# Four-layer graph neural network over 64 graphs of 256 nodes

A Trainium2 kernel in raw Bass, and a series of changes to it. Each change is traced through the code, then its result is given.

The kernel keeps the node features of all 64 graphs in `keep["x"]` and handles the graphs in 16 groups of four, with `prepare` first loading the weights and folding the third-layer ones. `layers01` computes the first two layers: each engine runs its own `Fori(0, GROUPS)` loop, and the sync queue loads `adj` for the four graphs of a group. Tensor transposes and multiplies into the PSUM tensors `ps_pair`, `ps_gate` and `ps_work`; Scalar evaluates functions and copies results out, Vector does elementwise work and Pool takes powers and some products. Only semaphores order the engines, with thresholds such as `g + 1` for a count raised once per group and `done + (b + 1)` for one raised once per graph. `layer2` and `layer3` follow the same scheme with their own buffers and semaphores.

## The inputs

The reference program's inputs, by name, type and shape:

~~~text
x: float32 [64, 256, 128]
adj: float32 [64, 256, 256]
L0_gnn_W: float32 [128, 128]
L0_gnn_b: float32 [128]
L1_gnn_att_w: float32 [256]
L1_gnn_att_b: float32 []
L2_gnn_W1: float32 [256, 128]
L2_gnn_b1: float32 [128]
L2_gnn_g1: float32 [128]
L2_gnn_be1: float32 [128]
L2_gnn_W2: float32 [256, 128]
L2_gnn_b2: float32 [128]
L2_gnn_g2: float32 [128]
L2_gnn_be2: float32 [128]
L3_gnn_ws0: float32 [128, 128]
L3_gnn_bs0: float32 [128]
L3_gnn_wd0: float32 [128, 128]
L3_gnn_bd0: float32 [128]
L3_gnn_wn0: float32 [128, 128]
L3_gnn_bn0: float32 [128]
L3_gnn_wu0: float32 [384, 128]
L3_gnn_bu0: float32 [128]
L3_gnn_ws1: float32 [128, 128]
L3_gnn_bs1: float32 [128]
L3_gnn_wd1: float32 [128, 128]
L3_gnn_bd1: float32 [128]
L3_gnn_wn1: float32 [128, 128]
L3_gnn_bn1: float32 [128]
L3_gnn_wu1: float32 [384, 128]
L3_gnn_bu1: float32 [128]
L3_gnn_ws2: float32 [256, 128]
L3_gnn_bs2: float32 [128]
L3_gnn_wd2: float32 [256, 128]
L3_gnn_bd2: float32 [128]
L3_gnn_wn2: float32 [256, 128]
L3_gnn_bn2: float32 [128]
L3_gnn_wu2: float32 [384, 128]
L3_gnn_bu2: float32 [128]
L3_gnn_ws3: float32 [384, 128]
L3_gnn_bs3: float32 [128]
L3_gnn_wd3: float32 [384, 128]
L3_gnn_bd3: float32 [128]
L3_gnn_wn3: float32 [384, 128]
L3_gnn_bn3: float32 [128]
L3_gnn_wu3: float32 [384, 128]
L3_gnn_bu3: float32 [128]
~~~

## The kernel

This version passes the check below. Parts that the changes do not touch are left out, as marked.

~~~python
from contextlib import ExitStack
import concourse.bass as bass
from concourse import mybir
P = 128
ALU = mybir.AluOpType
ACT = mybir.ActivationFunctionType
AX = mybir.AxisListType
F32 = mybir.dt.float32
BF16 = mybir.dt.bfloat16
I32 = mybir.dt.int32
U32 = mybir.dt.uint32
B, N, D = 64, 256, 128
NB = N // P
GB = 4
GROUPS = B // GB
LN_EPS = 1e-5
L3_IN = (1, 1, 2, 3)
L3_ORDER = ((0,), (1,), (2, 1), (3, 1, 0))
class Scope:
    def __init__(self, nc, stack, prefix):
        self.nc, self.stack, self.prefix = nc, stack, prefix
    def sb(self, name, shape, dtype=F32):
        return self.stack.enter_context(self.nc.sbuf_tensor(self.prefix + name, shape, dtype))
    def psum(self, name, shape, dtype=F32):
        return self.stack.enter_context(self.nc.psum_tensor(self.prefix + name, shape, dtype))
    def sem(self, name):
        return self.stack.enter_context(self.nc.semaphore(self.prefix + name))
def prepare(nc, w, keep):
    with ExitStack() as stack:
# ... lines 30 to 45 left out
        def wide(l, kt):
            return sum(L3_IN[:l]) + kt
        @block.sync
        def _(sp):
            n = 0
            def load(dst, src):
                sp.dma_start(dst, src).then_inc(loaded, 16)
            for i, (l, k, t) in enumerate(tiles):
                if t == 0:
                    src = w[f"L3_gnn_w{kinds[k]}{l}"].rearrange("(t p) d -> p t d", p=P)
                    load(raw[:, i:i + L3_IN[l], :], src)
                    n += 1
            for l in range(4):
                load(wu[:, l], w[f"L3_gnn_wu{l}"].rearrange("(t p) d -> p t d", p=P))
                for c, name in enumerate(("bs", "bd", "bn", "bu")):
                    load(bcol[:, l, c:c + 1], w[f"L3_gnn_{name}{l}"].rearrange("(p a) -> p a", a=1))
                n += 5
            for name, dst in keep["broadcast"].items():
                load(dst[:], w[name].partition_broadcast(P))
                n += 1
            load(keep["W0"][:], w["L0_gnn_W"])
            for c in range(2):
                load(keep["att2"][:, c:c + 1], w["L1_gnn_att_w"][c * D:(c + 1) * D].rearrange("(p a) -> p a", a=1))
            load(keep["attb"][:], w["L1_gnn_att_b"].partition_broadcast(P))
            load(keep["W1"][:], w["L2_gnn_W1"].rearrange("(t p) d -> p t d", p=P))
            load(keep["W2"][:], w["L2_gnn_W2"].rearrange("(t p) d -> p t d", p=P))
            n += 6
            for g in range(GROUPS):
                load(keep["x"][:, g * GB:(g + 1) * GB],
                     w["x"][g * GB:(g + 1) * GB].rearrange("b (k p) d -> p b k d", p=P))
                n += 1
            sp.wait_ge(loaded, 16 * n)
            sp.sem_inc(stored, 1)
            sp.sem_inc(keep["ready"], 1)
        ident, ones, neg_half = keep["ident"], keep["ones"], keep["neg_half"]
        @block.gpsimd
        def _(pool):
            nc.gpsimd.memset(ident[:], 0.0).then_inc(consts, 1)
            pool.wait_ge(consts, 1)
            nc.gpsimd.affine_select(out=ident[:], in_=ident[:], compare_op=ALU.not_equal, fill=1.0, base=0,
                                    pattern=[[-1, P]], channel_multiplier=1).then_inc(consts, 1)
            nc.gpsimd.memset(ones[:], 1.0).then_inc(consts, 1)
            nc.gpsimd.memset(neg_half[:], -0.5).then_inc(consts, 1)
        @block.tensor
        def _(pe):
            pe.wait_ge(stored, 1)
            pe.wait_ge(consts, 4)
            for i, (l, k, t) in enumerate(tiles):
                if i >= 2:
                    pe.wait_ge(copied, i - 1)
                nc.tensor.transpose(ps_turn[i % 2][:, 0:P], raw[:, i, :], ident[:]).then_inc(turned, 1)
                pe.wait_ge(copied, i + 1)
                if i >= 2:
                    pe.wait_ge(kept, i - 1)
                nc.tensor.matmul(ps_fold[i % 2][:, 0:P], rawT[:, i % 2, :], wu[:, l, third[kinds[k]], :],
                                 start=True, stop=True).then_inc(folded, 1)
            pe.wait_ge(widened, 8)
            for l in range(4):
                if l >= 2:
                    pe.wait_ge(biased, l - 1)
                bank = ps_bias[l % 2]
                nc.tensor.matmul(bank[:, 0:D], bwide[:, 2 * l, :], wu[:, l, 0, :], start=True, stop=True)
                nc.tensor.matmul(bank[:, D:2 * D], bwide[:, 2 * l + 1, :], wu[:, l, 2, :], start=True, stop=True)
                nc.tensor.matmul(bank[:, 2 * D:2 * D + 1], wu[:, l, 1, :], bcol[:, l, 2:3],
                                 start=True, stop=True).then_inc(folded, 1)
        @block.scalar
        def _(act):
            for i in range(len(tiles)):
                act.wait_ge(turned, i + 1)
                if i >= 2:
                    act.wait_ge(folded, i - 1)
                nc.scalar.activation(rawT[:, i % 2, :], ps_turn[i % 2][:, 0:P], ACT.Copy).then_inc(copied, 1)
        @block.vector
        def _(dve):
            dve.wait_ge(stored, 1)
            dve.wait_ge(consts, 4)
            for l in range(4):
                for c in range(2):
                    nc.vector.tensor_scalar(bwide[:, 2 * l + c, :], ones[:], bcol[:, l, c:c + 1], None,
                                            ALU.mult).then_inc(widened, 1)
            for i, (l, k, t) in enumerate(tiles):
                dve.wait_ge(folded, i + 1)
                kt = wide(l, t)
                dst = keep["l3_wn"][:, kt, :] if kinds[k] == "n" else keep["l3_wsd"][:, kt, (k == 1) * D:(k == 1) * D + D]
                nc.vector.tensor_copy(dst, ps_fold[i % 2][:, 0:P]).then_inc(kept, 1)
            for l in range(4):
                dve.wait_ge(folded, len(tiles) + l + 1)
                nc.vector.tensor_copy(keep["l3_bsd"][:, l, :], ps_bias[l % 2][:, 0:2 * D])
                nc.vector.tensor_tensor(keep["l3_c"][:, l:l + 1], ps_bias[l % 2][:, 2 * D:2 * D + 1], bcol[:, l, 3:4],
                                        ALU.add).then_inc(biased, 1)
MIN_NORM = 1e-15
MAX_TANH = 1.0 - 1e-7
L0_EPS = 1e-6
def layers01(nc, w, keep):
    with ExitStack() as stack:
# ... lines 141 to 155 left out
        sumT = s.sb("sumT", [P, GB, N])
        z0 = s.sb("z0", [P, units, D])
        z0_low = s.sb("z0_low", [P, units, D])
        h = s.sb("h", [P, units, D + 1])
        hT = s.sb("hT", [P, GB, N])
        hT_m2 = s.sb("hT_m2", [P, GB, N])
        cols = s.sb("cols", [P, units, 16])
        rows = s.sb("rows", [4, GB, 4, N])
        pair = s.sb("pair", [P, GB, 2, NB * N])
        diff = s.sb("diff", [P, GB, NB * N])
        total = s.sb("total", [P, GB, NB * N])
        gate = s.sb("gate", [P, GB, NB * N])
        tangent = s.sb("tangent", [P, units, D])
        half = s.sb("half", [P, units])
        small = {n: s.sb("s_" + n, [P, units]) for n in (
            "p", "pc", "pn", "rpn", "u", "ln_a", "ln_b", "at", "scale", "one_p", "lam", "dot", "alpha", "kb", "ka",
            "norm2", "norm2c", "norm1", "rlam", "targ", "th", "rnorm", "f", "f2", "y2", "hu", "hu2", "xy2", "num",
            "py2", "den", "denc", "rden", "ch", "cu0", "cu", "b1")}
        names = ("consts", "degree_ready", "eps_ready", "norm_ready", "var_ready", "rstd_ready", "hn_ready", "adj_turned", "adjT_kept",
                 "sum_made", "sum_kept", "out_made", "z0_low_ready", "exp_ready", "x_ready", "var1_ready", "rstd1_ready",
                 "h_ready", "h_turned", "hT_kept", "hT_m2_kept", "lr_made", "pc_ready", "pn_ready", "rpn_ready", "u_ready",
                 "lns_ready", "cols_ready", "cols_turned", "rows_kept", "pair_made", "gate_made", "pair_clamped", "ln_ready",
                 "diff_ready", "total_ready", "s_ready", "coef_ready", "u_clipped", "artanh_ready", "sigmoid_ready",
                 "gated", "c_ready", "s_made", "norm2_ready", "norm1_ready", "targ_ready", "th_ready", "group_done",
                 "abs_step", "out_used")
        sem = {n: s.sem(n) for n in names}
        adj_in = [s.sem(f"adj_in{b}") for b in range(GB)]
        ps_pair = [s.psum(f"ps_pair{i}", [P, 2, NB * N]) for i in range(2)]
        ps_gate = [s.psum(f"ps_gate{i}", [P, NB * N]) for i in range(2)]
        ps_work = [s.psum(f"ps_work{i}", [P, NB * N]) for i in range(2)]
        ps_s = ps_work + ps_gate
        block = stack.enter_context(nc.Block())
        def of(b):
            return slice(b * NB, (b + 1) * NB)
        @block.sync
        def _(sp):
            with sp.Fori(0, GROUPS) as g:
                done = sp.snap(g * GB)
                for b in range(GB):
                    sp.dma_start(adj[:, of(b)], w["adj"][bass.ds(done + b, 1)].rearrange(
                        "b (k p) j -> p (b k) j", p=P)).then_inc(adj_in[b], 16)
                group, graphs = sp.snap(g + 1), sp.snap(done + GB)
                sp.wait_ge(sem["degree_ready"], group)
                sp.wait_ge(sem["adj_turned"], graphs)
                sp.sem_inc(keep["held"], 1)
        @block.gpsimd
        def _(pool):
            nc.gpsimd.memset(half[:], 0.5)
            nc.gpsimd.memset(cols[:], 0.0)
            pool.drain()
            for c in (1, 3, 4, 9, 14):
                nc.gpsimd.memset(cols[:, :, c:c + 1], 1.0)
            pool.drain().then_inc(sem["consts"], 1)
            minus_half = keep["neg_half"][:, 0:units]
            with pool.Fori(0, GROUPS) as g:
                done = pool.snap(g * GB)
                pool.wait_ge(sem["var_ready"], g + 1)
                nc.gpsimd.tensor_tensor(rstd[:], var[:], minus_half, ALU.pow).then_inc(sem["rstd_ready"], 1)
                pool.wait_ge(sem["eps_ready"], g + 1)
                nc.gpsimd.tensor_tensor(norm[:], degree_eps[:], minus_half, ALU.pow).then_inc(sem["norm_ready"], 1)
                pool.wait_ge(sem["var1_ready"], g + 1)
                nc.gpsimd.tensor_tensor(rstd[:], var[:], minus_half, ALU.pow).then_inc(sem["rstd1_ready"], 1)
                pool.wait_ge(sem["pc_ready"], g + 1)
                nc.gpsimd.tensor_tensor(small["pn"][:], small["pc"][:], half[:], ALU.pow).then_inc(sem["pn_ready"], 1)
                nc.gpsimd.tensor_tensor(small["rpn"][:], small["pc"][:], minus_half, ALU.pow).then_inc(sem["rpn_ready"], 1)
                for b in range(GB):
                    pool.wait_ge(sem["ln_ready"], done + (b + 1))
                    nc.gpsimd.tensor_tensor(total[:, b], pair[:, b, 0], pair[:, b, 1], ALU.add).then_inc(sem["total_ready"], 1)
                for b in range(GB):
                    pool.wait_ge(sem["sigmoid_ready"], done + (b + 1))
                    nc.gpsimd.tensor_tensor(gate[:, b], gate[:, b], adjT[:, b].rearrange("p k n -> p (k n)"),
                                            ALU.mult).then_inc(sem["gated"], 1)
                pool.wait_ge(sem["norm2_ready"], g + 1)
                nc.gpsimd.tensor_tensor(small["norm1"][:], small["norm2c"][:], half[:], ALU.pow).then_inc(sem["norm1_ready"], 1)
        @block.scalar
        def _(act):
            with act.Fori(0, GROUPS) as g:
                done = act.snap(g * GB)
                for b in range(GB):
                    act.wait_ge(adj_in[b], g * 16 + 16)
                    for k in range(NB):
                        u = b * NB + k
                        if u >= 2:
                            act.wait_ge(sem["abs_step"], g * units + (u - 1))
                        nc.scalar.activation(junk[:, u % 2], adj[:, u], ACT.Abs,
                                             accum_out=degree[:, u:u + 1]).then_inc(sem["abs_step"], 1)
                act.wait_ge(sem["abs_step"], g * units + units)
                act.sem_inc(sem["degree_ready"], 1)
                for b in range(GB):
                    act.wait_ge(sem["adj_turned"], done + (b + 1))
                    nc.scalar.activation(adjT[:, b].rearrange("p k n -> p (k n)"), ps_pair[b // 2][:, b % 2], ACT.Copy)\
                        .then_inc(sem["adjT_kept"], 1)
                for b in range(GB):
                    act.wait_ge(sem["sum_made"], done + (b + 1))
                    nc.scalar.activation(sumT[:, b], ps_work[b % 2][:, 0:N], ACT.Copy).then_inc(sem["sum_kept"], 1)
                for b in range(GB):
                    act.wait_ge(sem["z0_low_ready"], done + (b + 1))
                    nc.scalar.activation(z0_low[:, of(b)], z0_low[:, of(b)], ACT.Exp).then_inc(sem["exp_ready"], 1)
                for b in range(GB):
                    act.wait_ge(sem["h_turned"], done + (b + 1))
                    nc.scalar.activation(hT[:, b], ps_work[b % 2][:, 0:N], ACT.Copy).then_inc(sem["hT_kept"], 1)
                act.wait_ge(sem["u_ready"], g + 1)
                nc.scalar.activation(small["ln_a"][:], small["u"][:], ACT.Ln, bias=1.0)
                nc.scalar.activation(small["ln_b"][:], small["u"][:], ACT.Ln, bias=1.0, scale=-1.0).then_inc(sem["lns_ready"], 1)
                for b in range(GB):
                    act.wait_ge(sem["cols_turned"], done + (b + 1))
                    nc.scalar.activation(rows[:, b], ps_pair[b % 2][0:4].rearrange("p a (c n) -> p (a c) n", c=2),
                                         ACT.Copy).then_inc(sem["rows_kept"], 1)
                for b in range(GB):
                    act.wait_ge(sem["pair_clamped"], done + (b + 1))
                    nc.scalar.activation(pair[:, b], pair[:, b], ACT.Ln).then_inc(sem["ln_ready"], 1)
                for b in range(GB):
                    act.wait_ge(sem["diff_ready"], done + (b + 1))
                    nc.scalar.activation(diff[:, b], diff[:, b], ACT.Exp, scale=0.5).then_inc(sem["s_ready"], 1)
                    act.wait_ge(sem["total_ready"], done + (b + 1))
                    nc.scalar.activation(total[:, b], total[:, b], ACT.Exp, scale=-0.5).then_inc(sem["coef_ready"], 1)
                for b in range(GB):
                    act.wait_ge(sem["u_clipped"], done + (b + 1))
                    act.wait_ge(sem["total_ready"], done + (b + 1))
                    nc.scalar.activation(pair[:, b, 0], diff[:, b], ACT.Ln, bias=1.0)
                    nc.scalar.activation(pair[:, b, 1], diff[:, b], ACT.Ln, bias=1.0, scale=-1.0)\
                        .then_inc(sem["artanh_ready"], 1)
                for b in range(GB):
                    act.wait_ge(sem["gate_made"], done + (b + 1))
                    nc.scalar.activation(gate[:, b], ps_s[b][:], ACT.Sigmoid).then_inc(sem["sigmoid_ready"], 1)
                act.wait_ge(sem["targ_ready"], g + 1)
                nc.scalar.activation(small["th"][:], small["targ"][:], ACT.Tanh).then_inc(sem["th_ready"], 1)
        @block.tensor
        def _(pe):
            pe.wait_ge(sem["consts"], 1)
            with pe.Fori(0, GROUPS) as g:
                done = pe.snap(g * GB)
                for b in range(GB):
                    pe.wait_ge(adj_in[b], g * 16 + 16)
                    for ki in range(NB):
                        for kj in range(NB):
                            ins = nc.tensor.transpose(ps_pair[b // 2][:, b % 2, kj * N + ki * P:kj * N + (ki + 1) * P],
                                                      adj[:, b * NB + ki, kj * P:(kj + 1) * P], ident[:])
                    ins.then_inc(sem["adj_turned"], 1)
                for b in range(GB):
                    pe.wait_ge(sem["adjT_kept"], done + (b + 1))
                    pe.wait_ge(sem["hn_ready"], done + (b + 1))
                    if b >= 2:
                        pe.wait_ge(sem["sum_kept"], done + (b - 1))
                    for k in range(NB):
                        ins = nc.tensor.matmul(ps_work[b % 2][:, 0:N], hn[:, b * NB + k], adjT[:, b, k],
                                               start=k == 0, stop=k == NB - 1)
                    ins.then_inc(sem["sum_made"], 1)
                for b in range(GB):
                    pe.wait_ge(sem["sum_kept"], done + (b + 1))
                    for k in range(NB):
                        ins = nc.tensor.matmul(ps_pair[b // 2][:, b % 2, k * P:(k + 1) * P],
                                               sumT[:, b, k * P:(k + 1) * P], keep["W0"][:], start=True, stop=True)
                    ins.then_inc(sem["out_made"], 1)
                pe.wait_ge(sem["sum_kept"], done + GB)
                for b in range(GB):
                    pe.wait_ge(sem["h_ready"], done + (b + 1))
                    if b >= 2:
                        pe.wait_ge(sem["hT_kept"], done + (b - 1))
                    for k in range(NB):
                        ins = nc.tensor.transpose(ps_work[b % 2][:, k * P:(k + 1) * P], h[:, b * NB + k, 0:D], ident[:])
                    ins.then_inc(sem["h_turned"], 1)
                for b in range(GB):
                    pe.wait_ge(sem["hT_kept"], done + (b + 1))
                    for k in range(NB):
                        u = b * NB + k
                        ins = nc.tensor.matmul(ps_gate[0][:, 2 * u:2 * u + 2], hT[:, b, k * P:(k + 1) * P],
                                               keep["att2"][:], start=True, stop=True)
                ins.then_inc(sem["lr_made"], 1)
                pe.wait_ge(sem["cols_ready"], g + 1)
                pe.wait_ge(sem["hT_m2_kept"], done + GB)
                def turn_cols(b):
                    for q in range(4):
                        for k in range(NB):
                            ins = nc.tensor.transpose(ps_pair[b % 2][0:4, q // 2, (q % 2) * N + k * P:(q % 2) * N + (k + 1) * P],
                                                      cols[:, b * NB + k, 4 * q:4 * q + 4], ident[:])
                    ins.then_inc(sem["cols_turned"], 1)
                turn_cols(0)
                turn_cols(1)
                for b in range(GB):
                    pe.wait_ge(sem["rows_kept"], done + (b + 1))
                    for kj in range(NB):
                        left = rows[:, b, 0, kj * P:(kj + 1) * P]
                        for q in range(2):
                            out = ps_pair[b % 2][:, q, kj * N:(kj + 1) * N]
                            nc.tensor.matmul(out, hT_m2[:, b, kj * P:(kj + 1) * P], hT[:, b], start=True, stop=False)
                            ins = nc.tensor.matmul(out, left, rows[:, b, 1 + q], start=False, stop=True)
                    ins.then_inc(sem["pair_made"], 1)
                    for kj in range(NB):
                        ins = nc.tensor.matmul(ps_s[b][:, kj * N:(kj + 1) * N], rows[:, b, 0, kj * P:(kj + 1) * P],
                                               rows[:, b, 3], start=True, stop=True)
                    ins.then_inc(sem["gate_made"], 1)
                    if b + 2 < GB:
                        pe.wait_ge(sem["pair_clamped"], done + (b + 1))
                        turn_cols(b + 2)
                pe.wait_ge(sem["sigmoid_ready"], done + GB)
                for b in range(GB):
                    pe.wait_ge(sem["c_ready"], done + (b + 1))
                    for ki in range(NB):
                        for kj in range(NB):
                            ins = nc.tensor.matmul(ps_s[b][:, ki * (D + 1):(ki + 1) * (D + 1)],
                                                   pair[:, b, 0, kj * N + ki * P:kj * N + (ki + 1) * P],
                                                   h[:, b * NB + kj], start=kj == 0, stop=kj == NB - 1)
                    ins.then_inc(sem["s_made"], 1)
                pe.wait_ge(sem["group_done"], g + 1)
                pe.sem_inc(keep["held"], 1)
        @block.vector
        def _(dve):
            v = nc.vector
            dve.wait_ge(sem["consts"], 1)
            sm = {n: t[:] for n, t in small.items()}
            def layernorm_sums(xg, then):
                for u in range(units):
                    v.bn_stats(stats[:, u], xg[:, u])
                dve.drain()
                for u in range(units):
                    v.bn_aggr(mv[:, u], stats[:, u])
                dve.drain()
                v.tensor_scalar(var[:], mv[:, :, 1], LN_EPS, None, ALU.add).then_inc(then, 1)
            with dve.Fori(0, GROUPS) as g:
                done = dve.snap(g * GB)
                xg = x[:, bass.ds(done, GB)].rearrange("p b k d -> p (b k) d")
                layernorm_sums(xg, sem["var_ready"])
                dve.wait_ge(sem["degree_ready"], g + 1)
                v.tensor_scalar(degree_eps[:], degree[:], L0_EPS, None, ALU.add).then_inc(sem["eps_ready"], 1)
                dve.wait_ge(sem["rstd_ready"], g + 1)
                for u in range(units):
                    v.tensor_scalar(normed[:, u], xg[:, u], mv[:, u, 0:1], rstd[:, u:u + 1], ALU.subtract, ALU.mult)
                dve.drain()
                dve.wait_ge(sem["norm_ready"], g + 1)
                for b in range(GB):
                    for u in range(b * NB, (b + 1) * NB):
                        ins = v.tensor_scalar(hn[:, u], normed[:, u], 0.0, norm[:, u:u + 1], ALU.max, ALU.mult)
                    ins.then_inc(sem["hn_ready"], 1)
                for b in range(GB):
                    dve.wait_ge(sem["out_made"], done + (b + 1))
                    for k in range(NB):
                        u = b * NB + k
                        v.scalar_tensor_tensor(z0[:, u], ps_pair[b // 2][:, b % 2, k * P:(k + 1) * P],
                                               norm[:, u:u + 1], bc["L0_gnn_b"][:], ALU.mult, ALU.add)
                dve.drain()
                for b in range(GB):
                    v.tensor_scalar(z0_low[:, of(b)], z0[:, of(b)], 0.0, None, ALU.min).then_inc(sem["z0_low_ready"], 1)
                v.scalar_tensor_tensor(normed[:], z0[:], 0.0, xg, ALU.max, ALU.add)
                dve.drain()
                for b in range(GB):
                    dve.wait_ge(sem["exp_ready"], done + (b + 1))
                    v.scalar_tensor_tensor(xg[:, of(b)], z0_low[:, of(b)], -1.0, normed[:, of(b)], ALU.add, ALU.add)\
                        .then_inc(sem["x_ready"], 1)
                dve.wait_ge(sem["x_ready"], done + GB)
                dve.sem_inc(keep["held"], 1)
                layernorm_sums(xg, sem["var1_ready"])
                dve.wait_ge(sem["rstd1_ready"], g + 1)
                for u in range(units):
                    v.tensor_scalar(normed[:, u], xg[:, u], mv[:, u, 0:1], rstd[:, u:u + 1], ALU.subtract, ALU.mult)
                dve.drain()
                for b in range(GB):
                    v.tensor_scalar(h[:, of(b), 0:D], normed[:, of(b)], 0.0, None, ALU.max).then_inc(sem["h_ready"], 1)
                for u in range(units):
                    v.scalar_tensor_tensor(hn[:, u], normed[:, u], 0.0, normed[:, u], ALU.max, ALU.mult,
                                           accum_out=small["p"][:, u:u + 1])
                dve.drain()
                v.tensor_scalar(sm["pc"], sm["p"], MIN_NORM, None, ALU.max).then_inc(sem["pc_ready"], 1)
# ... lines 419 to 424 left out
                for b in range(GB):
                    dve.wait_ge(sem["hT_kept"], done + (b + 1))
                    v.tensor_scalar(hT_m2[:, b], hT[:, b], -2.0, None, ALU.mult).then_inc(sem["hT_m2_kept"], 1)
                dve.wait_ge(sem["pn_ready"], g + 1)
                v.tensor_scalar(sm["u"], sm["pn"], MAX_TANH, None, ALU.min).then_inc(sem["u_ready"], 1)
# ... lines 430 to 435 left out
                dve.wait_ge(sem["lr_made"], g + 1)
                lr = ps_gate[0][:, 0:2 * units].rearrange("p (u c) -> p u c", c=2)
                v.tensor_tensor(cols[:, :, 15], lr[:, :, 0], sm["scale"], ALU.mult)
                v.tensor_tensor(sm["at"], lr[:, :, 1], sm["scale"], ALU.mult)
# ... lines 440 to 442 left out
                for b in range(GB):
                    dve.wait_ge(sem["pair_made"], done + (b + 1))
                    v.tensor_scalar(pair[:, b], ps_pair[b % 2][:], MIN_NORM, None, ALU.max).then_inc(sem["pair_clamped"], 1)
                for b in range(GB):
                    dve.wait_ge(sem["ln_ready"], done + (b + 1))
# ... lines 448 to 459 left out
                for b in range(GB):
                    dve.wait_ge(sem["gated"], done + (b + 1))
                    v.tensor_tensor(pair[:, b, 0], total[:, b], gate[:, b], ALU.mult).then_inc(sem["c_ready"], 1)
                for b in range(GB):
                    dve.wait_ge(sem["s_made"], done + (b + 1))
                    for k in range(NB):
                        u = b * NB + k
                        v.scalar_tensor_tensor(hn[:, u], ps_s[b][:, k * (D + 1):k * (D + 1) + D], 1.0, h[:, u, 0:D],
                                               ALU.mult, ALU.mult, accum_out=small["dot"][:, u:u + 1])
                dve.drain()
                for b in range(GB):
                    v.scalar_tensor_tensor(small["alpha"][:, of(b)], small["dot"][:, of(b)], -2.0,
                                           ps_s[b][:, 0:NB * (D + 1)].rearrange("p (k d) -> p k d", k=NB)[:, :, D],
                                           ALU.mult, ALU.add)
                v.tensor_tensor(sm["kb"], sm["lam"], sm["b1"], ALU.mult)
# ... lines 475 to 483 left out
                for u in range(units):
                    b, k = divmod(u, NB)
                    v.scalar_tensor_tensor(tangent[:, u], ps_s[b][:, k * (D + 1):k * (D + 1) + D], small["kb"][:, u:u + 1],
                                           hn[:, u], ALU.mult, ALU.subtract)
                dve.drain()
# ... lines 489 to 526 left out
                dve.wait_ge(sem["group_done"], g + 1)
                dve.sem_inc(keep["held"], 1)
SLOTS = N + 8
CHUNKS = -(-SLOTS // P)
UNITS = GB * NB
HALF = UNITS // 2
LOWEST = -3.4028235e38
def layer2(nc, w, keep):
    with ExitStack() as stack:
# ... lines 536 to 562 left out
        h = s.sb("h", [P, UNITS, D])
        hT = s.sb("hT", [P, GB, N])
        m = s.sb("m", [P, UNITS, 2, D])
        parts = s.sb("parts", [P, UNITS, 3, 2 * D], BF16)
# ... lines 567 to 592 left out
        def wide(t):
            return t[:].rearrange("p (a d) -> p a d", a=1).broadcast_to((P, UNITS, D))
        @block.sync
        def _(sp):
            with sp.Fori(0, GROUPS) as g:
                done = sp.snap(g * GB)
                for b in range(GB):
                    sp.dma_start(adj[:, b * NB:(b + 1) * NB], w["adj"][bass.ds(done + b, 1)].rearrange(
                        "b (k p) j -> p (b k) j", p=P)).then_inc(adj_in[b], 16)
                sp.wait_ge(sem["index_ready"], g + 1)
                sp.sem_inc(keep["held"], 1)
        @block.gpsimd
        def _(pool):
# ... lines 606 to 617 left out
            with pool.Fori(0, GROUPS) as g:
# ... lines 619 to 632 left out
                pool.wait_ge(sem["slots_ready"], g + 1)
                pool.sem_inc(keep["held"], 1)
                n = pool.value_load(n_slots[0:1, 0:1], min_val=1, max_val=N)
                pairs = pool.snap((n + 1) // 2)
# ... lines 637 to 653 left out
        def _(act):
            act.sem_inc(sem["msg_ready"], 2)
            count = act.alloc_register("l2_before_act")
            act.reg_mov(count, 0)
            with act.Fori(0, GROUPS) as g:
# ... lines 659 to 670 left out
                act.wait_ge(sem["h_turned"], g + 1)
                nc.scalar.activation(hT[:], ps_spread[:].rearrange("p (b n) -> p b n", b=GB), ACT.Copy).then_inc(sem["h_kept"], 1)
                for b in range(GB):
                    units = slice(b * NB, (b + 1) * NB)
# ... lines 675 to 686 left out
                act.wait_ge(sem["slots_ready"], g + 1)
                act.sem_inc(keep["held"], 1)
                n = act.value_load(n_slots[0:1, 0:1], min_val=1, max_val=N)
                pairs = act.snap((n + 1) // 2)
                before = act.snap(count)
                def keep_spread(ahead):
                    act.wait_ge(sem["spread_made"], ahead + 1)
                    nc.scalar.activation(spread[:], ps_spread[:], ACT.Copy).then_inc(sem["spread_kept"], 1)
# ... lines 695 to 714 left out
        def _(dve):
# ... lines 716 to 726 left out
            dve.wait_ge(sem["consts"], 1)
            dve.sem_inc(sem["z_made"], 2)
            count = dve.alloc_register("l2_before_dve")
            dve.reg_mov(count, 0)
            with dve.Fori(0, GROUPS) as g:
# ... lines 732 to 762 left out
                dve.wait_ge(sem["slots_ready"], g + 1)
                dve.sem_inc(keep["held"], 1)
                n = dve.value_load(n_slots[0:1, 0:1], min_val=1, max_val=N)
                pairs = dve.snap((n + 1) // 2)
# ... lines 767 to 780 left out
                def pick(ahead, par):
                    dve.wait_ge(sem["spread_kept"], ahead + 1)
                    for k in range(NB):
                        ins = nc.vector.tensor_scalar(onehot[:, par, k], spread[:], node_of[:, k:k + 1], None, ALU.is_equal)
                    ins.then_inc(sem["onehot_ready"], 1)
# ... lines 786 to 839 left out
                dve.wait_ge(sem["x_done"], g + 1)
                dve.sem_inc(keep["held"], 1)
        @block.tensor
        def _(pe):
            pe.sem_inc(sem["summed"], 1)
            pe.wait_ge(sem["consts"], 1)
            pe.wait_ge(sem["w1_ready"], 1)
            count = pe.alloc_register("l2_before_pe")
            pe.reg_mov(count, 0)
            with pe.Fori(0, GROUPS) as g:
# ... lines 850 to 857 left out
                for b in range(GB):
                    for k in range(NB):
                        lane = (b % 2) * 4 + 2 * k
                        ins = nc.tensor.matmul(ps_m[b // 2][:, lane:lane + 2], hT[:, b, k * P:(k + 1) * P], W1c[:],
                                               start=True, stop=True)
                    ins.then_inc(sem["m_made"], 1)
# ... lines 864 to 873 left out
                pe.wait_ge(sem["index_kept"], g * CHUNKS + CHUNKS)
                pe.sem_inc(keep["held"], 1)
                n = pe.value_load(n_slots[0:1, 0:1], min_val=1, max_val=N)
                pairs = pe.snap((n + 1) // 2)
                before = pe.snap(count)
                def spread_out(slot):
                    for c in range(2):
                        ins = nc.tensor.matmul(ps_spread[:, c * 512:(c + 1) * 512],
                                               ident16[:, bass.ds(slot % P, 1)].broadcast_to((P, P)),
                                               indexT[:, bass.ds(slot // P, 1), c * 512:(c + 1) * 512].rearrange("p a n -> p (a n)"),
                                               start=True, stop=True)
                    ins.then_inc(sem["spread_made"], 1)
# ... lines 886 to 897 left out
                def aggregate(par):
                    for u in range(UNITS):
                        ins = nc.tensor.matmul(ps_agg[:, u // NB, (u % NB) * P:(u % NB + 1) * P], msg[par][:, u], diag[par][:, u],
                                               start=False, stop=False, skip_group_check=True)
                    ins.then_inc(sem["summed"], 1)
# ... lines 903 to 932 left out
                for u in range(UNITS):
                    b, k = divmod(u, NB)
                    nc.tensor.matmul(ps_spread[:, u * P:(u + 1) * P], hT[:, b, k * P:(k + 1) * P], keep["W2"][:, 0],
                                     start=True, stop=False)
                    ins = nc.tensor.matmul(ps_spread[:, u * P:(u + 1) * P], aggT[:, b, k * P:(k + 1) * P], keep["W2"][:, 1],
                                           start=False, stop=True)
                ins.then_inc(sem["upd_made"], 1)
                pe.wait_ge(sem["x_done"], g + 1)
                pe.sem_inc(keep["held"], 1)
def layer3(nc, w, keep, out):
    with ExitStack() as stack:
# ... lines 944 to 963 left out
        names = ("summed", "clamped", "inv_ready", "stats_ready", "mv_ready", "var_ready", "rstd_ready",
                 "normed_ready", "h_ready", "adj_turned", "row_scaled", "col_scaled", "row_turned", "row_kept",
                 "col_turned", "col_kept", "h_turned", "h_kept", "sd_made", "sd_kept", "f_made", "f_kept",
                 "f_turned", "x_ready", "col_squared", "row_squared")
# ... lines 968 to 975 left out
        @block.sync
        def _(sp):
            with sp.Fori(0, GROUPS) as g:
                done = sp.snap(g * GB)
                for b in range(GB):
                    sp.dma_start(adj[:, b], w["adj"][bass.ds(done + b, 1)].rearrange(
                        "b (k p) j -> p (b k) j", p=P)).then_inc(adj_in[b], 16)
                for b in range(GB):
                    sp.wait_ge(sem["x_ready"], done + (b + 1))
                    sp.dma_start(out[bass.ds(done + b, 1)].rearrange("b (k p) d -> p (b k) d", p=P),
                                 xout[:, b]).then_inc(x_stored[b], 16)
                for b in range(GB):
                    sp.wait_ge(x_stored[b], g * 16 + 16)
                sp.sem_inc(keep["held"], 1)
        @block.gpsimd
        def _(pool):
            with pool.Fori(0, GROUPS) as g:
                done = pool.snap(g * GB)
                pool.wait_ge(sem["mv_ready"], (done + GB))
                pool.sem_inc(keep["held"], 1)
                nc.gpsimd.tensor_scalar(var[:], mv[:, :, :, 1], LN_EPS, 1.0, ALU.add, ALU.mult).then_inc(sem["var_ready"], 1)
                pool.wait_ge(sem["var_ready"], g + 1)
                nc.gpsimd.tensor_tensor(rstd[:], var[:], neg_half[:, 0:GB * NB].rearrange("p (b k) -> p b k", b=GB),
                                        ALU.pow).then_inc(sem["rstd_ready"], 1)
                for b in range(GB):
                    pool.wait_ge(sem["clamped"], done + (b + 1))
                    nc.gpsimd.tensor_tensor(inv[:, b], clamped[:, b], neg_half[:, 0:2 * NB].rearrange(
                        "p (a k) -> p a k", a=2), ALU.pow).then_inc(sem["inv_ready"], 1)
        @block.vector
        def _(dve):
            with dve.Fori(0, GROUPS) as g:
# ... lines 1007 to 1011 left out
                for b in range(GB):
                    dve.wait_ge(sem["stats_ready"], done + (b + 1))
                    dve.sem_inc(keep["held"], 1)
                    for k in range(NB):
                        ins = nc.vector.bn_aggr(mv[:, b, k], stats[:, b, k])
# ... lines 1017 to 1055 left out
        def _(act):
            with act.Fori(0, GROUPS) as g:
                done = act.snap(g * GB)
                for b in range(GB):
                    act.wait_ge(adj_in[b], g * 16 + 16)
                    for k in range(NB):
                        ins = nc.scalar.activation(junk[:, b, 0], adj[:, b, k], ACT.Square, accum_out=sums[:, b, 0, k:k + 1])
                        ins.then_inc(sem["row_squared"], 1)
                        act.wait_ge(sem["row_squared"], (done + b) * NB + (k + 1))
                    act.wait_ge(sem["adj_turned"], done + (b + 1))
                    for k in range(NB):
                        ins = nc.scalar.activation(junk[:, b, 1], ps_adj[b][:, k], ACT.Square,
                                                   accum_out=sums[:, b, 1, k:k + 1])
                        if k < NB - 1:
                            ins.then_inc(sem["col_squared"], 1)
                            act.wait_ge(sem["col_squared"], (done + (b + 1)))
                    ins.then_inc(sem["summed"], 1)
                for b in range(GB):
                    act.wait_ge(sem["h_turned"], done + (b + 1))
                    nc.scalar.activation(fT[:, b, 0], ps_f[b % 2][:, 0:N], ACT.Copy).then_inc(sem["h_kept"], 1)
                for b in range(GB):
                    act.wait_ge(sem["row_turned"], done + (b + 1))
                    nc.scalar.activation(rowT[:, b], ps_turn[b % 2][:], ACT.Copy).then_inc(sem["row_kept"], 1)
                for b in range(GB):
                    act.wait_ge(sem["col_turned"], done + (b + 1))
                    nc.scalar.activation(colA[:, b], ps_turn[b % 2][:], ACT.Copy).then_inc(sem["col_kept"], 1)
                for l in range(4):
                    for b in range(GB):
                        n = (4 * g + l) * GB + (b + 1)
                        act.wait_ge(sem["f_made"], n)
                        nc.scalar.activation(fT[:, b, l + 1], ps_f[b % 2][:, 0:N], ACT.Tanh,
                                             bias=keep["l3_c"][:, l:l + 1]).then_inc(sem["f_kept"], 1)
        @block.tensor
        def _(pe):
            def turn(dst, src, last_sem):
                for kr in range(NB):
                    for kc in range(NB):
                        ins = nc.tensor.transpose(dst[:, kc, kr * P:(kr + 1) * P], src[:, kr, kc * P:(kc + 1) * P], ident[:])
                ins.then_inc(last_sem, 1)
            with pe.Fori(0, GROUPS) as g:
                done = pe.snap(g * GB)
                for b in range(GB):
                    pe.wait_ge(adj_in[b], g * 16 + 16)
                    turn(ps_adj[b], adj[:, b], sem["adj_turned"])
                for b in range(GB):
                    pe.wait_ge(sem["h_ready"], done + (b + 1))
# ... lines 1102 to 1155 left out
def build(nc, w, out, layers=(0, 2, 3)):
    with ExitStack() as stack:
# ... lines 1158 to 1178 left out
        else:
            with ExitStack() as st:
                o = st.enter_context(nc.semaphore("o"))
                block = st.enter_context(nc.Block())
                @block.sync
                def _(sp):
                    for g in range(GROUPS):
                        sp.dma_start(out[g * GB:(g + 1) * GB].rearrange("b (k p) d -> p b k d", p=P), keep["x"][:, g * GB:(g + 1) * GB]).then_inc(o, 16)
                    sp.wait_ge(o, 16 * GROUPS)
INPUTS = (["x", "adj", "L0_gnn_W", "L0_gnn_b", "L1_gnn_att_w", "L1_gnn_att_b"]
          + [f"L2_gnn_{n}" for n in ("W1", "b1", "g1", "be1", "W2", "b2", "g2", "be2")]
          + [f"L3_gnn_{n}{l}" for l in range(4) for n in ("ws", "bs", "wd", "bd", "wn", "bn", "wu", "bu")])
def kernel(**inputs):
# ... lines 1192 to 1196 left out
    for name in INPUTS:
# ... lines 1198 to 1201 left out
        w[name] = nc.dram_tensor("in_" + name, a.shape, mybir.dt.from_np(a.dtype), kind="ExternalInput").ap()
    out = nc.dram_tensor("out_x", (B, N, D), F32, kind="ExternalOutput").ap()
# ... lines 1204 to 1206 left out
~~~

## The check

Each version is built for the chip and then run in the instruction-level simulator with its race detector on. The run must end, and the outputs must be finite and agree with the reference within bounds. A version can fail by a data race (a PSUM bank conflict among them), a semaphore race, a deadlock, NaN or inf, wrong values, a read of memory that it has not written, or a refusal by the build. The simulator fills memory that was never written with NaN and refuses most reads of bytes that still belong to an earlier tile.

## Change 1, to the kernel above

This one passes the check and is taken as given; some later changes start from it.

~~~diff
--- before.py
+++ after.py
@@ -194,9 +194,8 @@
                 for b in range(GB):
                     sp.dma_start(adj[:, of(b)], w["adj"][bass.ds(done + b, 1)].rearrange(
                         "b (k p) j -> p (b k) j", p=P)).then_inc(adj_in[b], 16)
-                group, graphs = sp.snap(g + 1), sp.snap(done + GB)
-                sp.wait_ge(sem["degree_ready"], group)
-                sp.wait_ge(sem["adj_turned"], graphs)
+                sp.wait_ge(sem["degree_ready"], g + 1)
+                sp.wait_ge(sem["adj_turned"], done + GB)
                 sp.sem_inc(keep["held"], 1)
         @block.gpsimd
         def _(pool):
~~~

## Change 2, on top of change 1

~~~diff
--- before.py
+++ after.py
@@ -195,6 +195,7 @@
                     sp.dma_start(adj[:, of(b)], w["adj"][bass.ds(done + b, 1)].rearrange(
                         "b (k p) j -> p (b k) j", p=P)).then_inc(adj_in[b], 16)
                 sp.wait_ge(sem["degree_ready"], g + 1)
+                sp.sem_inc(keep["held"], 1)
                 sp.wait_ge(sem["adj_turned"], done + GB)
                 sp.sem_inc(keep["held"], 1)
         @block.gpsimd
@@ -303,7 +304,7 @@
                 for b in range(GB):
                     pe.wait_ge(sem["sum_kept"], done + (b + 1))
                     for k in range(NB):
-                        ins = nc.tensor.matmul(ps_pair[b // 2][:, b % 2, k * P:(k + 1) * P],
+                        ins = nc.tensor.matmul(ps_gate[b % 2][:, (b // 2) * N + k * P:(b // 2) * N + (k + 1) * P],
                                                sumT[:, b, k * P:(k + 1) * P], keep["W0"][:], start=True, stop=True)
                     ins.then_inc(sem["out_made"], 1)
                 pe.wait_ge(sem["sum_kept"], done + GB)
~~~

The change adds a `keep["held"]` increment between the sync queue's two waits and makes Tensor write the `W0` product to `ps_gate[b % 2]` instead of `ps_pair`. Two things are to be checked: whether Vector's `z0` step reads the same bank and columns that the `W0` matmuls write, and whether no wait depends on the exact count of `keep["held"]`.

The `W0` matmuls now write `ps_gate[b % 2]` from column `(b // 2) * N + k * P` on, and the last one of each graph raises `out_made`. Vector, released by `out_made`, still reads `ps_pair[b // 2][:, b % 2, k * P:(k + 1) * P]`. Those columns were filled earlier in the same group by the `adj` transposes, which write `kj * N + ki * P:kj * N + (ki + 1) * P`; with `kj = 0` and `ki = k` they are exactly the columns that `z0` takes.

So `z0` becomes `norm` times transposed adjacency entries plus `L0_gnn_b`. The bytes are written and finite, and the transposes precede the `W0` matmuls on Tensor's queue, so nothing stops the read. `z0` feeds both `z0_low` and `normed`; the `Exp` of `z0_low`, less 1, plus `normed` becomes the new `xg`, for all four graphs of all 16 groups.

The extra `sp.sem_inc(keep["held"], 1)` leaves both sync waits in place, and the printed lines that name `keep["held"]` only increment it. The product with `W0` never enters `x`, and the later layers work on wrong features.

Verdict: it gives wrong values.

Result: the version gave wrong values.

~~~text
output 0 (64, 256, 128): relative error 8.747e-01 (under 2e-2 is asked for); farthest at (59, 185, 122): -3.0986671447753906 for 29.009784698486328
~~~

## Change 3, on top of change 1

~~~diff
--- before.py
+++ after.py
@@ -195,6 +195,7 @@
                     sp.dma_start(adj[:, of(b)], w["adj"][bass.ds(done + b, 1)].rearrange(
                         "b (k p) j -> p (b k) j", p=P)).then_inc(adj_in[b], 16)
                 sp.wait_ge(sem["degree_ready"], g + 1)
+                sp.sem_inc(keep["held"], 1)
                 sp.wait_ge(sem["adj_turned"], done + GB)
                 sp.sem_inc(keep["held"], 1)
         @block.gpsimd
@@ -390,7 +391,7 @@
                     dve.wait_ge(sem["out_made"], done + (b + 1))
                     for k in range(NB):
                         u = b * NB + k
-                        v.scalar_tensor_tensor(z0[:, u], ps_pair[b // 2][:, b % 2, k * P:(k + 1) * P],
+                        v.scalar_tensor_tensor(z0[:, u], ps_gate[b % 2][:, (b // 2) * N + k * P:(b // 2) * N + (k + 1) * P],
                                                norm[:, u:u + 1], bc["L0_gnn_b"][:], ALU.mult, ALU.add)
                 dve.drain()
                 for b in range(GB):
~~~

The change adds a `keep["held"]` increment between the sync queue's two waits and makes Vector's `z0` step read slices of `ps_gate[b % 2]` in place of `ps_pair`. Two things are to be checked: whether the `W0` matmuls counted by `out_made` write the slices that `z0` now reads, and whether no wait depends on the exact count of `keep["held"]`.

The `W0` matmuls still write `ps_pair[b // 2][:, b % 2, k * P:(k + 1) * P]`, and the last one of each graph raises `out_made`. Vector's `z0` step waits for that count and then reads `ps_gate[b % 2]`. In the first group, at `b = 0` and `k = 0`, it reads `ps_gate[0][:, 0:128]`.

Tensor's earliest write to `ps_gate[0]` is the `att2` matmul. That needs `hT_kept`, which needs `h_turned`, which needs `h_ready`, and Vector raises `h_ready` further down its own queue, after `z0`. So in the first group no instruction of this layer has written these bytes when they are read. `layers01` takes four banks for `ps_pair`, two for `ps_gate` and two for `ps_work`, all eight, after `prepare` has used PSUM for its own tensors. The simulator refuses such a read; a chip would return old contents, and `z0` would be wrong there too.

The extra `keep["held"]` increment leaves the sync queue's two waits standing, and the printed lines that name this semaphore only raise it. The read of `ps_gate[0]` is what fails.

Verdict: it reads memory that it has not written, or goes out of bounds.

Result: the version read memory that it had not written, or went out of bounds.

~~~text
RuntimeError: Attempt to read data for psum tensor l01_ps_gate0 (id: 9) accessed memory that's potentially conflicting with
  - w_ps_bias0 (line 25, 
~~~

## Change 4, on top of change 1

This one passes the check and is taken as given; later changes start from it.

~~~diff
--- before.py
+++ after.py
@@ -195,6 +195,7 @@
                     sp.dma_start(adj[:, of(b)], w["adj"][bass.ds(done + b, 1)].rearrange(
                         "b (k p) j -> p (b k) j", p=P)).then_inc(adj_in[b], 16)
                 sp.wait_ge(sem["degree_ready"], g + 1)
+                sp.sem_inc(keep["held"], 1)
                 sp.wait_ge(sem["adj_turned"], done + GB)
                 sp.sem_inc(keep["held"], 1)
         @block.gpsimd
~~~

## Change 5, on top of change 4

~~~diff
--- before.py
+++ after.py
@@ -312,6 +312,7 @@
                     pe.wait_ge(sem["h_ready"], done + (b + 1))
                     if b >= 2:
                         pe.wait_ge(sem["hT_kept"], done + (b - 1))
+                        pe.wait_ge(sem["hT_m2_kept"], done + (b - 1))
                     for k in range(NB):
                         ins = nc.tensor.transpose(ps_work[b % 2][:, k * P:(k + 1) * P], h[:, b * NB + k, 0:D], ident[:])
                     ins.then_inc(sem["h_turned"], 1)
~~~

The change makes Tensor also wait on `hT_m2_kept` before it transposes `h` into a `ps_work` bank for the third and fourth graphs of a group. Two things are to be checked: whether Vector reaches the awaited `hT_m2` writes without needing anything Tensor issues after this wait, and whether the threshold `done + (b - 1)` matches the increments of `hT_m2_kept` in every group.

The new wait applies at `b = 2` and `b = 3`. Ahead of it Tensor has issued the transposes of graphs 0 and 1, which raise `h_turned` to `4g + 1` and `4g + 2` with no new wait in front. Scalar copies those two graphs and raises `hT_kept` to the same numbers. Vector's `hT_m2` loop waits for `hT_kept` at `done + (b + 1)`, so its first two writes need just these two of the four copies. Vector raises all four `h_ready` counts before that loop, and its printed wait on Tensor's later `lr_made` stands after it. In the printed lines, the chain from Tensor through Scalar and Vector back to the wait uses only work that Tensor issued earlier.

`hT_m2_kept` rises once per graph, four times per group, in graph order on Vector's queue. It stands at `4g` when group `g` begins its loop. `done + (b - 1)` is `4g + 1` at `b = 2` and `4g + 2` at `b = 3`, the counts that graphs 0 and 1 of the same group raise. The threshold is met in each of the 16 groups, and Tensor proceeds.

Verdict: it passes the check.

Result: the version passed the check.
